# Rotary embedding on the vector engine split into a cosine step and an add step, and overlapped by one unit across the first group's query heads

A Trainium2 kernel in raw Bass, reviewed for correctness before it was run.

## The reference

~~~python
import numpy as np
import jax
import jax.numpy as jnp
def _softmax(x, axis=-1):
    return jax.nn.softmax(x, axis=axis)
def _gelu(x):
    return jax.nn.gelu(x, approximate=True)
def _silu(x):
    return jax.nn.silu(x)
def _sigmoid(x):
    return jax.nn.sigmoid(x)
def _layernorm(x, axis=-1, eps=1e-05):
    m = jnp.mean(x, axis=axis, keepdims=True)
    v = jnp.var(x, axis=axis, keepdims=True)
    return (x - m) / jnp.sqrt(v + eps)
def _scatter_add(tgt, idx, src, axis=0):
    return tgt.at[idx].add(src)
def _segment_sum(src, seg, n):
    return jax.ops.segment_sum(src, seg, n)
kernel_name = 'mk_decoder_preln_d1_seqx_r8_4acd30'
def setup_inputs(seed: int=0):
    np.random.seed(seed)
    _w = jnp.asarray
    def _rec_inputs():
        import jax
        import jax.numpy as jnp
        _rk = jax.random.key(seed)
        x = -0.0003929 + 0.9999 * jax.random.normal(jax.random.fold_in(_rk, 1), (32, 56, 256), jnp.float32)
        _lenS = 56 - jax.random.randint(jax.random.fold_in(_rk, 7), (32,), 0, max(1, 56 // 4) + 1, jnp.int32)
        _lenS2 = 1500 - jax.random.randint(jax.random.fold_in(_rk, 8), (32,), 0, max(1, 1500 // 4) + 1, jnp.int32)
        _ctx_2048P = jax.random.normal(jax.random.fold_in(_rk, 11), (32, 16, 256), jnp.float32)
        _ctx_2048c = jax.random.dirichlet(jax.random.fold_in(_rk, 511), 0.3 * jnp.ones((16,), jnp.float32), (32, 1500))
        _ctx_2048t = jnp.einsum('bsk,bkd->bsd', _ctx_2048c, _ctx_2048P)
        _ctx_2048t = _ctx_2048t * jax.lax.rsqrt(jnp.mean(jnp.square(_ctx_2048t)) + 1e-12) * 0.953939
        ctx_2048 = -0.000514642 + 1.00011 * (_ctx_2048t + 0.3 * jax.random.normal(jax.random.fold_in(_rk, 611), (32, 1500, 256), jnp.float32))
        _validS = jnp.arange(56)[None, :] < _lenS[:, None]
        _validS2 = jnp.arange(1500)[None, :] < _lenS2[:, None]
        _causal = jnp.tril(jnp.ones((56, 56), dtype=bool))
        mask_BxS2_ik0 = jnp.where(jnp.broadcast_to(_validS2[:, :], (32, 1500)), 0, 1).astype(jnp.int32)
        return (x, ctx_2048, mask_BxS2_ik0)
    x, ctx_2048, mask_BxS2_ik0 = _rec_inputs()
    def _L0_attn_setup():
        import jax, jax.numpy as jnp
        import numpy as np
        DIM = 256
        DIM_HEAD = 128
        HEADS = 16
        EPS = 1e-05
        def _rotate_half(t):
            d2 = t.shape[-1] // 2
            x1, x2 = (t[..., :d2], t[..., d2:])
            return jnp.concatenate([-x2, x1], axis=-1)
        def _rotary_pos(n, dim_head, dtype):
            inv_freq = 1.0 / 10000.0 ** (jnp.arange(0, dim_head, 2, dtype=jnp.float32) / dim_head)
            freqs = jnp.arange(n, dtype=jnp.float32)[:, None] * inv_freq[None, :]
            return jnp.concatenate([freqs, freqs], axis=-1).astype(dtype)
        key = jax.random.key(seed)
        ks = jax.random.split(key, 4)
        b, n = (2, 256)
        x = jax.random.normal(ks[0], (b, n, DIM), dtype=jnp.float32)
        gamma = jnp.ones((DIM,), dtype=jnp.float32)
        Wq = jax.random.normal(ks[1], (DIM, HEADS * DIM_HEAD), dtype=jnp.float32) * DIM ** (-0.5)
        Wkv = jax.random.normal(ks[2], (DIM, 2 * DIM_HEAD), dtype=jnp.float32) * DIM ** (-0.5)
        Wo = jax.random.normal(ks[3], (HEADS * DIM_HEAD, DIM), dtype=jnp.float32) * (HEADS * DIM_HEAD) ** (-0.5)
        return {'x': x, 'gamma': gamma, 'Wq': Wq, 'Wkv': Wkv, 'Wo': Wo}
    _L0_attn_all = _L0_attn_setup()
    _L0_attn_in = {k: v for k, v in _L0_attn_all.items() if k in ('gamma', 'Wq', 'Wkv', 'Wo')}
    del _L0_attn_all
    def _L0_xattn_setup():
        import jax, jax.numpy as jnp
        import numpy as np
        import math
        H = 256
        NH = 16
        HD = H // NH
        EPS_LN = 1e-05
        RES_SCALE_MAX = 0.3
        def _nan_clean(x, lim=10000.0):
            return jnp.nan_to_num(x, nan=0.0, posinf=lim, neginf=-lim)
        key = jax.random.key(seed)
        ks = jax.random.split(key, 12)
        B, S, T = (4, 256, 32)
        std = 1.0 / math.sqrt(H)
        return {'hidden_states': jax.random.normal(ks[0], (B, S, H), jnp.float32), 'audio_tokens': jax.random.normal(ks[1], (B, T, H), jnp.float32), 'attention_mask': jax.random.randint(ks[2], (B, T), 0, 2, jnp.int32), 'Wq': jax.random.normal(ks[3], (H, H), jnp.float32) * std, 'bq': jnp.zeros((H,), jnp.float32), 'Wk': jax.random.normal(ks[4], (H, H), jnp.float32) * std, 'bk': jnp.zeros((H,), jnp.float32), 'Wv': jax.random.normal(ks[5], (H, H), jnp.float32) * std, 'bv': jnp.zeros((H,), jnp.float32), 'Wo': jax.random.normal(ks[6], (H, H), jnp.float32) * std, 'bo': jnp.zeros((H,), jnp.float32), 'ln_gamma': jnp.ones((H,), jnp.float32), 'ln_beta': jnp.zeros((H,), jnp.float32), 'residual_scale': jnp.float32(0.05)}
    _L0_xattn_all = _L0_xattn_setup()
    _L0_xattn_in = {k: v for k, v in _L0_xattn_all.items() if k in ('Wq', 'bq', 'Wk', 'bk', 'Wv', 'bv', 'Wo', 'bo', 'ln_gamma', 'ln_beta', 'residual_scale')}
    del _L0_xattn_all
    def _L0_ffn_setup():
        import jax, jax.numpy as jnp
        import numpy as np
        D_MODEL = 256
        HIDDEN = 4 * D_MODEL
        B, S = (2, 512)
        def bit_linear(x, w, b):
            gamma_x = jnp.clip(jnp.max(jnp.abs(x), axis=-1, keepdims=True), 1e-05, None)
            scale_x = 127.0 / gamma_x
            x_dq = jnp.clip(jnp.round(x * scale_x), -128.0, 127.0) / scale_x
            x_ste = x + jax.lax.stop_gradient(x_dq - x)
            gamma_w = jnp.clip(jnp.mean(jnp.abs(w)), 1e-05, None)
            w_dq = jnp.clip(jnp.round(w / gamma_w), -1.0, 1.0) * gamma_w
            w_ste = w + jax.lax.stop_gradient(w_dq - w)
            return jnp.einsum('bsd,hd->bsh', x_ste, w_ste) + b
        key = jax.random.key(seed)
        ks = jax.random.split(key, 7)
        std = 0.02
        return {'x': jax.random.normal(ks[0], (B, S, D_MODEL), dtype=jnp.float32), 'gate_w': jax.random.normal(ks[1], (HIDDEN, D_MODEL), dtype=jnp.float32) * std, 'gate_b': jnp.zeros((HIDDEN,), dtype=jnp.float32), 'val_w': jax.random.normal(ks[2], (HIDDEN, D_MODEL), dtype=jnp.float32) * std, 'val_b': jnp.zeros((HIDDEN,), dtype=jnp.float32), 'out_w': jax.random.normal(ks[3], (D_MODEL, HIDDEN), dtype=jnp.float32) * std, 'out_b': jnp.zeros((D_MODEL,), dtype=jnp.float32)}
    _L0_ffn_all = _L0_ffn_setup()
    _L0_ffn_in = {k: v for k, v in _L0_ffn_all.items() if k in ('gate_w', 'gate_b', 'val_w', 'val_b', 'out_w', 'out_b')}
    del _L0_ffn_all
    return {'x': x, 'ctx_2048': ctx_2048, 'mask_BxS2_ik0': mask_BxS2_ik0, 'L0_attn_gamma': _L0_attn_in['gamma'], 'L0_attn_Wq': _L0_attn_in['Wq'], 'L0_attn_Wkv': _L0_attn_in['Wkv'], 'L0_attn_Wo': _L0_attn_in['Wo'], 'L0_xattn_Wq': _L0_xattn_in['Wq'], 'L0_xattn_bq': _L0_xattn_in['bq'], 'L0_xattn_Wk': _L0_xattn_in['Wk'], 'L0_xattn_bk': _L0_xattn_in['bk'], 'L0_xattn_Wv': _L0_xattn_in['Wv'], 'L0_xattn_bv': _L0_xattn_in['bv'], 'L0_xattn_Wo': _L0_xattn_in['Wo'], 'L0_xattn_bo': _L0_xattn_in['bo'], 'L0_xattn_ln_gamma': _L0_xattn_in['ln_gamma'], 'L0_xattn_ln_beta': _L0_xattn_in['ln_beta'], 'L0_xattn_residual_scale': _L0_xattn_in['residual_scale'], 'L0_ffn_gate_w': _L0_ffn_in['gate_w'], 'L0_ffn_gate_b': _L0_ffn_in['gate_b'], 'L0_ffn_val_w': _L0_ffn_in['val_w'], 'L0_ffn_val_b': _L0_ffn_in['val_b'], 'L0_ffn_out_w': _L0_ffn_in['out_w'], 'L0_ffn_out_b': _L0_ffn_in['out_b']}
def reference(x, ctx_2048, mask_BxS2_ik0, L0_attn_gamma, L0_attn_Wq, L0_attn_Wkv, L0_attn_Wo, L0_xattn_Wq, L0_xattn_bq, L0_xattn_Wk, L0_xattn_bk, L0_xattn_Wv, L0_xattn_bv, L0_xattn_Wo, L0_xattn_bo, L0_xattn_ln_gamma, L0_xattn_ln_beta, L0_xattn_residual_scale, L0_ffn_gate_w, L0_ffn_gate_b, L0_ffn_val_w, L0_ffn_val_b, L0_ffn_out_w, L0_ffn_out_b):
    import jax
    import jax.numpy as jnp
    def _L0_attn_ref(x, gamma, Wq, Wkv, Wo):
        import jax, jax.numpy as jnp
        import numpy as np
        DIM = 256
        DIM_HEAD = 128
        HEADS = 16
        EPS = 1e-05
        def _rotate_half(t):
            d2 = t.shape[-1] // 2
            x1, x2 = (t[..., :d2], t[..., d2:])
            return jnp.concatenate([-x2, x1], axis=-1)
        def _rotary_pos(n, dim_head, dtype):
            inv_freq = 1.0 / 10000.0 ** (jnp.arange(0, dim_head, 2, dtype=jnp.float32) / dim_head)
            freqs = jnp.arange(n, dtype=jnp.float32)[:, None] * inv_freq[None, :]
            return jnp.concatenate([freqs, freqs], axis=-1).astype(dtype)
        b, n, dim = x.shape
        h, dh = (HEADS, DIM_HEAD)
        scale = dh ** (-0.5)
        mu = jnp.mean(x, axis=-1, keepdims=True)
        var = jnp.var(x, axis=-1, keepdims=True)
        xn = (x - mu) * jax.lax.rsqrt(var + EPS) * gamma
        q = (xn @ Wq).reshape(b, n, h, dh).transpose(0, 2, 1, 3)
        kv = xn @ Wkv
        k, v = (kv[..., :dh], kv[..., dh:])
        pos = _rotary_pos(n, dh, x.dtype)
        cos, sin = (jnp.cos(pos), jnp.sin(pos))
        q = q * cos + _rotate_half(q) * sin
        k = k * cos + _rotate_half(k) * sin
        q = q * scale
        sim = jnp.einsum('bhid,bjd->bhij', q, k)
        causal = jnp.triu(jnp.ones((n, n), dtype=bool), k=1)
        neg = -jnp.finfo(sim.dtype).max
        sim = jnp.where(causal, neg, sim)
        sim = sim - jax.lax.stop_gradient(jnp.max(sim, axis=-1, keepdims=True))
        attn = jax.nn.softmax(sim, axis=-1)
        out = jnp.einsum('bhij,bjd->bhid', attn, v)
        out = out.transpose(0, 2, 1, 3).reshape(b, n, h * dh)
        return out @ Wo
    def _L0_xattn_ref(hidden_states, audio_tokens, attention_mask, Wq, bq, Wk, bk, Wv, bv, Wo, bo, ln_gamma, ln_beta, residual_scale):
        import jax, jax.numpy as jnp
        import numpy as np
        import math
        H = 256
        NH = 16
        HD = H // NH
        EPS_LN = 1e-05
        RES_SCALE_MAX = 0.3
        def _nan_clean(x, lim=10000.0):
            return jnp.nan_to_num(x, nan=0.0, posinf=lim, neginf=-lim)
        B, S, _ = hidden_states.shape
        T = audio_tokens.shape[1]
        hs = _nan_clean(hidden_states).astype(jnp.float32)
        at = _nan_clean(audio_tokens).astype(jnp.float32)
        def proj(x, W, b, L):
            y = x @ W.T + b
            return y.reshape(B, L, NH, HD).transpose(0, 2, 1, 3)
        q = _nan_clean(proj(hs, Wq, bq, S))
        k = _nan_clean(proj(at, Wk, bk, T))
        v = _nan_clean(proj(at, Wv, bv, T))
        scale = max(math.sqrt(HD), 1e-08)
        scores = jnp.einsum('bhsd,bhtd->bhst', q, k) / scale
        scores = jnp.clip(scores, -50.0, 50.0)
        scores = jnp.nan_to_num(scores, nan=0.0, posinf=50.0, neginf=-50.0)
        attend = (attention_mask.astype(jnp.float32) > 0.5)[:, None, None, :]
        scores = jnp.where(attend, scores, -10000.0)
        scores = jnp.clip(scores, -50.0, 50.0)
        probs = jax.nn.softmax(scores, axis=-1)
        probs = jnp.nan_to_num(probs, nan=0.0, posinf=1.0, neginf=0.0)
        probs = probs / (probs.sum(axis=-1, keepdims=True) + 1e-08)
        ctx = jnp.einsum('bhst,bhtd->bhsd', probs, v)
        ctx = ctx.transpose(0, 2, 1, 3).reshape(B, S, H)
        delta = _nan_clean(ctx @ Wo.T + bo)
        rs = jnp.clip(residual_scale, 0.0, RES_SCALE_MAX)
        delta = rs * delta
        mu = delta.mean(axis=-1, keepdims=True)
        var = jnp.mean((delta - mu) ** 2, axis=-1, keepdims=True)
        delta = (delta - mu) / jnp.sqrt(var + EPS_LN) * ln_gamma + ln_beta
        return delta
    def _L0_ffn_ref(x, gate_w, gate_b, val_w, val_b, out_w, out_b):
        import jax, jax.numpy as jnp
        import numpy as np
        D_MODEL = 256
        HIDDEN = 4 * D_MODEL
        B, S = (2, 512)
        def bit_linear(x, w, b):
            gamma_x = jnp.clip(jnp.max(jnp.abs(x), axis=-1, keepdims=True), 1e-05, None)
            scale_x = 127.0 / gamma_x
            x_dq = jnp.clip(jnp.round(x * scale_x), -128.0, 127.0) / scale_x
            x_ste = x + jax.lax.stop_gradient(x_dq - x)
            gamma_w = jnp.clip(jnp.mean(jnp.abs(w)), 1e-05, None)
            w_dq = jnp.clip(jnp.round(w / gamma_w), -1.0, 1.0) * gamma_w
            w_ste = w + jax.lax.stop_gradient(w_dq - w)
            return jnp.einsum('bsd,hd->bsh', x_ste, w_ste) + b
        gate = jax.nn.silu(bit_linear(x, gate_w, gate_b))
        val = bit_linear(x, val_w, val_b)
        return bit_linear(gate * val, out_w, out_b)
    x = x + _L0_attn_ref(_layernorm(x, axis=-1), L0_attn_gamma, L0_attn_Wq, L0_attn_Wkv, L0_attn_Wo)
    x = x + _L0_xattn_ref(_layernorm(x, axis=-1), ctx_2048, mask_BxS2_ik0, L0_xattn_Wq, L0_xattn_bq, L0_xattn_Wk, L0_xattn_bk, L0_xattn_Wv, L0_xattn_bv, L0_xattn_Wo, L0_xattn_bo, L0_xattn_ln_gamma, L0_xattn_ln_beta, L0_xattn_residual_scale)
    x = x + _L0_ffn_ref(_layernorm(x, axis=-1), L0_ffn_gate_w, L0_ffn_gate_b, L0_ffn_val_w, L0_ffn_val_b, L0_ffn_out_w, L0_ffn_out_b)
    return x
_drawn_inputs = setup_inputs
def setup_inputs(seed=0):
    import zlib
    import numpy as np
    out = dict(_drawn_inputs(seed))
    spreads = {'L0_attn_gamma': (1.0, 0.2),
     'L0_xattn_bq': (0.0, 0.269),
     'L0_xattn_bk': (0.0, 2.0),
     'L0_xattn_bv': (0.0, 0.1),
     'L0_xattn_bo': (0.0, 0.1),
     'L0_xattn_ln_gamma': (1.0, 0.2),
     'L0_xattn_ln_beta': (0.0, 0.1),
     'L0_ffn_gate_b': (0.0, 0.8),
     'L0_ffn_val_b': (0.0, 0.8),
     'L0_ffn_out_b': (0.0, 0.551)}
    factors = {'L0_ffn_gate_w': 7.683, 'L0_ffn_val_w': 7.478, 'L0_ffn_out_w': 6.798}
    for name, (base, spread) in spreads.items():
        noise = np.random.default_rng([zlib.crc32(name.encode()), seed]).standard_normal(out[name].shape)
        drawn = base * np.exp(spread * noise) if base else spread * noise
        out[name] = jnp.asarray(drawn.astype(out[name].dtype))
    for name, factor in factors.items():
        out[name] = (out[name] * factor).astype(out[name].dtype)
    return out
~~~

## The kernel before

This version passed the check below.

Parts that the change does not touch are left out, as marked.

~~~python
from contextlib import ExitStack
import numpy as np
import concourse.bass as bass
from concourse import mybir
from concourse.alu_op_type import AluOpType as ALU
F32 = mybir.dt.float32
F32R = mybir.dt.float32r
BF16 = mybir.dt.bfloat16
I32 = mybir.dt.int32
ACT = mybir.ActivationFunctionType
X = mybir.AxisListType.X
P = 128
BATCH, S, D = 32, 56, 256
T_CTX = 1500
DC = D // P
ROWS = 2 * S
PAIRS = BATCH // 2
AH, DH = 16, 128
XH, HD = 16, 16
HG, HJ = 4, 4
HR, HE = 4, 2
HID = 4 * D
EPS = 1e-5
GROUP = 4
GROUPS = BATCH // GROUP
GP = GROUP // 2
GR = GROUP * S
AU = AH // 2
SP = 64
RING = 3
TOTALS = (3, 7, 11)
N_EARLY = 11 + 2 * HJ
TILE = 125
CHUNK = 500
CT = CHUNK // TILE
BC = T_CTX // CHUNK
BT = T_CTX // TILE
PC = 2 * BC
PT = 2 * BT
QW = DC * HE * S
NT = PT // 2
BN = BT // 2
GATES = (7, 8)
SWAP = [HD + n % HD for n in range(2 * HD)]
VW = 2 * HD
ROUND = 12582912.0
LIMIT_LO, LIMIT_HI = float(np.exp(-50.0)), float(np.exp(50.0))
# ... lines 48 to 65 left out
def block_a(nc, dram, keep, early):
# ... lines 67 to 69 left out
    with ctx:
        def sb(name, shape, dt=F32):
            return ctx.enter_context(nc.sbuf_tensor(name, shape, dt))
        def sem(name):
            return ctx.enter_context(nc.semaphore(name))
# ... lines 75 to 100 left out
        xn2T = sb("xn2T", [P, DC, ROWS])
        swapped = [sb(f"swapped{n}", [P, 2 * GR]) for n in range(4)]
        by_cos = [sb(f"by_cos{n}", [P, 2 * GR]) for n in range(2)]
        keyT = [sb(f"keyT{n}", [P, GROUP, S]) for n in range(2)]
        values = [sb(f"values{n}", [P, GP, DH]) for n in range(2)]
        qT = [sb(f"qT{n}", [P, AU, GROUP, 2, SP]) for n in range(2)]
        masked = sb("masked", [P, AU, 2, S])
        maxima = sb("maxima", [P, AU, 2])
        probs = sb("probs", [P, AU, 2, SP])
        sums = sb("sums", [P, AU, 2])
        probsT = [sb(f"probsT{n}", [P, AU // 2, 2, S]) for n in range(2)]
        outT = sb("outT", [P, AH, ROWS])
        unit_ps = [ctx.enter_context(nc.psum_tensor(f"unit_ps{n}", [P, 512], F32)) for n in range(RING)]
        score_ps = ctx.enter_context(nc.psum_tensor("a_score_ps", [P, 2, 512], F32))
        turn_ps = ctx.enter_context(nc.psum_tensor("turn_ps", [P, AU // 2, P], F32))
        out_ps = ctx.enter_context(nc.psum_tensor("out_ps", [P, 2, 512], F32))
# ... lines 117 to 127 left out
        wq_in = [sem(f"wq_in{n}") for n in range(4)]
        wo_in = sem("wo_in")
        raw_in = [sem(f"raw_in{n}") for n in range(3)]
        pads_set = sem("pads_set")
        ones_set = sem("ones_set")
        step_a = sem("step_a")
        w_sums = sem("w_sums")
        raw_used = sem("raw_used")
        var_ready = sem("var_ready")
        rstd_ready = sem("rstd_ready")
        normed_ready = sem("normed_ready")
        var2_ready = sem("var2_ready")
        rstd2_ready = sem("rstd2_ready")
        normed2_ready = sem("normed2_ready")
        unit_filled = sem("unit_filled")
        unit_free = [sem(f"unit_free{n}") for n in range(RING)]
        xnT_ready = sem("xnT_ready")
        xn2T_ready = sem("xn2T_ready")
        swap_ready = sem("swap_ready")
        sin_ready = sem("sin_ready")
        rot_ready = sem("rot_ready")
        v_ready = sem("v_ready")
        scores_done = sem("scores_done")
        scores_read = sem("scores_read")
        masked_ready = sem("masked_ready")
        exp_ready = sem("exp_ready")
        probs_ready_a = sem("probs_ready_a")
        probs_turned = sem("probs_turned")
        probsT_ready = sem("probsT_ready")
        pv_done = sem("pv_done")
        outT_ready = sem("outT_ready")
        xq_ready = sem("xq_ready")
        SMALL = 5
        SMALL2 = 2
        W = [(dram["ffn_gate_wT"], "(c p) n -> p c n", gate_q), (dram["ffn_val_wT"], "(c p) n -> p c n", val_q),
             (dram["ffn_out_wT"], "(c p) n -> p c n", out_q)]
        half = AU // 2
        units = [("norm", 0), ("kv", 0)] + [("q", 0, u) for u in range(half)] + [("norm", 1)]
        units += [("q", 0, u) for u in range(half, AU)] + [("kv", 1)]
        for p in range(PAIRS):
            g, j = divmod(p, GP)
            more = [("q", g + 1, AU // 2 * j + k) for k in range(AU // 2)] if g + 1 < GROUPS else []
            units += more[0:1]
            if p >= 2:
                units += [("xq", p - 2)]
            if j and g + 2 < GROUPS:
                units += [("norm", g + 2)]
            units += more[1:2]
            if p in TOTALS:
                units += [("total", TOTALS.index(p))]
            if p:
                units += [("y", p - 1)]
            units += more[2:4]
            if p:
                units += [("norm2", p - 1)]
            if j and g + 2 < GROUPS:
                units += [("kv", g + 2)]
        units += [("xq", PAIRS - 2), ("y", PAIRS - 1), ("norm2", PAIRS - 1), ("xq", PAIRS - 1)]
        UNIT = {name: n for n, name in enumerate(units)}
        ROT = {name: n for n, name in enumerate([name for name in units if name[0] in ("kv", "q")])}
        def bank(name):
            return unit_ps[UNIT[name] % RING]
        def free(name):
            return unit_free[UNIT[name] % RING]
        block = ctx.enter_context(nc.Block())
        @block.sync
        def _(sp):
            x = dram["x"].rearrange("(n r) d -> r n d", r=ROWS)
            w = dram["attn_Wq"].rearrange("(c p) n -> p c n", p=P)
            sp.dma_start(rows[:, 0:2 * GP, :], x[:, 0:2 * GP, :]).then_inc(x_in[0], 16)
            for to, of in ((ident, dram["c_ident"]), (gamma, dram["attn_gamma"])):
                sp.dma_start(to[:, :], of).then_inc(small_in, 16)
            sp.dma_start(w_kv[:, :, :], dram["attn_Wkv"].rearrange("(c p) n -> p c n", p=P)).then_inc(wkv_in, 16)
            for to, of in ((cos, dram["c_cos"]), (sin, dram["c_sin"]), (causal, dram["c_causal"])):
                sp.dma_start(to[:, :], of).then_inc(small_in, 16)
            for n in range(4):
                sp.dma_start(w_q[:, :, 512 * n:512 * n + 512], w[:, :, 512 * n:512 * n + 512]).then_inc(wq_in[n], 16)
            sp.dma_start(rows[:, 2 * GP:PAIRS, :], x[:, 2 * GP:PAIRS, :]).then_inc(x_in[1], 16)
            sp.dma_start(w_o[:, :, :], dram["attn_Wo"].rearrange("(h p) n -> p h n", p=P)).then_inc(wo_in, 16)
            sp.dma_start(w_xq[:, :, :], dram["xattn_WqT"].rearrange("(c p) n -> p c n", p=P)).then_inc(small2_in, 16)
            sp.dma_start(b_xq[:, :], dram["xattn_bq"]).then_inc(small2_in, 16)
            for n, (src, how, _) in enumerate(W):
                if n:
                    sp.wait_ge(raw_used, n)
                c = src.shape[0] // P
                sp.dma_start(w_raw[:, :].rearrange("p (c n) -> p c n", c=c), src.rearrange(how, p=P))\
                  .then_inc(raw_in[n], 16)
                if n == 0:
                    for k, name in enumerate(("xattn_WkT", "xattn_WvT")):
                        sp.dma_start(early.w_f[:, k, :, :], dram[name].rearrange("(c p) n -> p c n", p=P))\
                          .then_inc(early_w_in, 16)
                    sp.wait_ge(early_zero, 2)
                    for to, of in early.loads(dram):
                        sp.dma_start(to, of).then_inc(early_in, 16)
            sp.wait_ge(raw_used, 3)
            for c in range(2):
                sp.dma_start(early.ring(c), context_chunk(dram, c)).then_inc(early_ctx_in[c], 16)
            sp.wait_ge(early_ctx_in[1], 16)
        @block.gpsimd
        def _(pool):
            nc.gpsimd.memset(early.idle[:, :], 0.0).then_inc(idle_set, 1)
            nc.gpsimd.memset(minus_half[:, :], -0.5).then_inc(ones_set, 1)
            for n in range(2):
                nc.gpsimd.memset(xnT[n][:, :, :, S:SP], 0.0).then_inc(pads_set, 1)
            for n in range(2):
                nc.gpsimd.memset(qT[n][:, :, :, :, S:SP], 0.0).then_inc(pads_set, 1)
            nc.gpsimd.memset(probs[:, :, :, S:SP], 0.0).then_inc(pads_set, 1)
            nc.gpsimd.memset(ones[:, :], 1.0).then_inc(ones_set, 1)
            nc.gpsimd.memset(early.b_v[:, :], 0.0).then_inc(early_zero, 1)
            nc.gpsimd.memset(early.w_xo[:, :, :], 0.0).then_inc(early_zero, 1)
            pool.wait_ge(ones_set, 2)
            def sines(name):
                r = ROT[name]
                w = GR if name[0] == "kv" else 2 * GR
                pool.wait_ge(swap_ready, r + 1)
                nc.gpsimd.tensor_tensor(swapped[r % 4][:, 0:w].rearrange("p (n s) -> p n s", s=S),
                                        swapped[r % 4][:, 0:w].rearrange("p (n s) -> p n s", s=S),
                                        sin[:, :].unsqueeze(1).to_broadcast([P, w // S, S]), ALU.mult).then_inc(sin_ready, 1)
            def power(p):
                pool.wait_ge(var2_ready, p + 1)
                nc.gpsimd.tensor_tensor(rstd2[:, p:p + 1], var_eps2[:, p:p + 1], minus_half[:, p:p + 1], ALU.pow)\
                  .then_inc(rstd2_ready, 1)
            def power1(g):
                at = slice(GP * g, GP * g + GP)
                pool.wait_ge(var_ready, g + 1)
                nc.gpsimd.tensor_tensor(rstd[:, at], var_eps[:, at], minus_half[:, at], ALU.pow).then_inc(rstd_ready, 1)
            power1(0)
            pool.wait_ge(small_in, 16 * SMALL)
            sines(("kv", 0))
            power1(1)
            for u in range(AU):
                sines(("q", 0, u))
                if u == half - 1:
                    power1(2)
            sines(("kv", 1))
            for p in range(PAIRS):
                g, j = divmod(p, GP)
                more = [("q", g + 1, AU // 2 * j + k) for k in range(AU // 2)] if g + 1 < GROUPS else []
                for name in more[0:2]:
                    sines(name)
                if j and g + 3 < GROUPS:
                    power1(g + 3)
                if p:
                    power(p - 1)
                if p == PAIRS - 1:
                    early.split_low(nc, pool, early_high)
                    early.spread_queries(nc, pool, queries)
                for name in more[2:4]:
                    sines(name)
                if j and g + 2 < GROUPS:
                    sines(("kv", g + 2))
            power(PAIRS - 1)
        @block.vector
        def _(dve):
            chain = Chain(dve, step_a)
            def norm_stats(first, last):
                for p in range(first, last):
                    chain.inc(nc.vector.bn_stats(stats[:, p, :], rows[:, p, :]))
                chain.wait()
                for p in range(first, last):
                    chain.inc(nc.vector.bn_aggr(moments[:, p, :], stats[:, p, :]))
                chain.wait()
                nc.vector.tensor_scalar(var_eps[:, first:last], moments[:, first:last, 1], 1.0 + EPS, EPS * EPS,
                                        ALU.mult, ALU.add).then_inc(var_ready, 1)
            def norm_rows(g):
                dve.wait_ge(rstd_ready, g + 1)
                for k in range(GP):
                    p = GP * g + k
                    nc.vector.tensor_scalar(normed[g % 2][:, k, :], rows[:, p, :], moments[:, p, 0:1], rstd[:, p:p + 1],
                                            ALU.subtract, ALU.mult).then_inc(normed_ready, 1)
            def rotary(name):
                r, g = ROT[name], name[1]
                w = GR if name[0] == "kv" else 2 * GR
                n = w // S
                def by_row(t):
                    return t.rearrange("p (n s) -> p n s", s=S)
                if name[0] == "kv":
                    dve.wait_ge(v_ready, g + 1)
                else:
                    dve.wait_ge(swap_ready, r + 1)
                chain.inc(nc.vector.tensor_tensor(by_row(by_cos[r % 2][:, 0:w]), by_row(bank(name)[:, 0:w]),
                                                  cos[:, :].unsqueeze(1).to_broadcast([P, n, S]), ALU.mult))
                chain.wait()
                nc.vector.sem_inc(free(name), 1)
                dve.wait_ge(sin_ready, r + 1)
                if name[0] == "kv":
                    dst = keyT[g % 2][:, :, :].rearrange("p b s -> p (b s)")
                    nc.vector.tensor_tensor(dst, by_cos[r % 2][:, 0:w], swapped[r % 4][:, 0:w], ALU.add).then_inc(rot_ready, 1)
                else:
                    dst = qT[g % 2][:, name[2], :, :, 0:S].rearrange("p b h s -> p h b s")
                    nc.vector.tensor_tensor(dst, by_cos[r % 2][:, :].rearrange("p (h b s) -> p h b s", h=2, s=S),
                                            swapped[r % 4][:, :].rearrange("p (h b s) -> p h b s", h=2, s=S),
                                            ALU.add).then_inc(rot_ready, 1)
            def less_max(p):
                dve.wait_ge(scores_done, p + 1)
                chain.inc(nc.vector.tensor_tensor(
                    masked[:, :, :, :].rearrange("p u b s -> p b u s"),
                    score_ps[:, :, 0:AU * S].rearrange("p b (u s) -> p b u s", s=S),
                    causal[:, :].unsqueeze(1).unsqueeze(1).to_broadcast([P, 2, AU, S]), ALU.add))
                chain.wait()
                nc.vector.sem_inc(scores_read, 1)
                chain(nc.vector.tensor_reduce(maxima[:, :, :], masked[:, :, :, :], X, ALU.max))
                nc.vector.tensor_tensor(masked[:, :, :, :], masked[:, :, :, :],
                                        maxima[:, :, :].unsqueeze(3).to_broadcast([P, AU, 2, S]),
                                        ALU.subtract).then_inc(masked_ready, 1)
            def normalise(p):
                dve.wait_ge(exp_ready, p + 1)
                chain(nc.vector.tensor_reduce(sums[:, :, :], probs[:, :, :, 0:S], X, ALU.add))
                chain(nc.vector.reciprocal(sums[:, :, :], sums[:, :, :]))
                nc.vector.tensor_tensor(probs[:, :, :, 0:S], probs[:, :, :, 0:S],
                                        sums[:, :, :].unsqueeze(3).to_broadcast([P, AU, 2, S]),
                                        ALU.mult).then_inc(probs_ready_a, 1)
            def residual(p):
                dve.wait_ge(unit_filled, UNIT[("y", p)] + 1)
                chain(nc.vector.tensor_tensor(rows[:, p, :], bank(("y", p))[0:ROWS, 0:D], rows[:, p, :], ALU.add))
                nc.vector.sem_inc(free(("y", p)), 1)
                chain(nc.vector.bn_stats(stats2[:, p, :], rows[:, p, :]))
                chain(nc.vector.bn_aggr(moments2[:, p, :], stats2[:, p, :]))
                nc.vector.tensor_scalar(var_eps2[:, p:p + 1], moments2[:, p, 1:2], EPS, None, ALU.add).then_inc(var2_ready, 1)
            def norm2_rows(p):
                dve.wait_ge(rstd2_ready, p + 1)
                nc.vector.tensor_scalar(normed2[:, :], rows[:, p, :], moments2[:, p, 0:1], rstd2[:, p:p + 1],
                                        ALU.subtract, ALU.mult).then_inc(normed2_ready, 1)
            def quantise(n, part):
                if part == 0:
                    dve.wait_ge(raw_in[n], 16)
                    nc.vector.tensor_reduce(w_sum[:, n:n + 1], w_raw[:, :], X, ALU.add, apply_absolute_value=True)\
                      .then_inc(w_sums, 1)
                elif part == 1:
                    name = ("total", n)
                    dve.wait_ge(unit_filled, UNIT[name] + 1)
                    chain(nc.vector.tensor_scalar(w_scale[:, n:n + 1], bank(name)[:, 0:1], 1.0 / (D * HID), 1e-5,
                                                  ALU.mult, ALU.max))
                    nc.vector.sem_inc(free(name), 1)
                    chain(nc.vector.reciprocal(w_inv[:, n:n + 1], w_scale[:, n:n + 1]))
                    chain.inc(nc.vector.tensor_scalar(w_raw[:, :], w_raw[:, :], w_inv[:, n:n + 1], ROUND, ALU.mult, ALU.add))
                elif part == 2:
                    chain.wait()
                    chain(nc.vector.tensor_scalar(w_raw[:, :], w_raw[:, :], -ROUND, -1.0, ALU.add, ALU.max))
                    nc.vector.tensor_scalar(W[n][2][:, :, :].rearrange("p c n -> p (c n)"), w_raw[:, :], 1.0, None, ALU.min)\
                      .then_inc(raw_used, 1)
            dve.wait_ge(x_in[0], 16)
            norm_stats(0, GP)
            norm_rows(0)
            dve.wait_ge(small_in, 16 * SMALL)
            dve.wait_ge(pads_set, 5)
            rotary(("kv", 0))
            norm_stats(GP, 2 * GP)
            rotary(("q", 0, 0))
            norm_rows(1)
            for u in range(1, half):
                rotary(("q", 0, u))
            dve.wait_ge(x_in[1], 16)
            norm_stats(2 * GP, 3 * GP)
            for u in range(half, AU):
                rotary(("q", 0, u))
            rotary(("kv", 1))
            for p in range(PAIRS):
                g, j = divmod(p, GP)
                more = [("q", g + 1, AU // 2 * j + k) for k in range(AU // 2)] if g + 1 < GROUPS else []
                less_max(p)
                for name in more[0:1]:
                    rotary(name)
                normalise(p)
                for name in more[1:2]:
                    rotary(name)
                if j == 0 and g + 2 < GROUPS:
                    norm_rows(g + 2)
                if j and g + 3 < GROUPS:
                    norm_stats(GP * (g + 3), GP * (g + 4))
                for n in range(3):
                    if p - TOTALS[n] in (-1, 0, 1):
                        quantise(n, p - TOTALS[n] + 1)
                if p:
                    residual(p - 1)
                for name in more[2:3]:
                    rotary(name)
                if p:
                    norm2_rows(p - 1)
                for name in more[3:4]:
                    rotary(name)
                if j and g + 2 < GROUPS:
                    rotary(("kv", g + 2))
                if p == PAIRS - 1:
                    early.set_up(nc, dve, chain, early_w_high, early_in)
            residual(PAIRS - 1)
            norm2_rows(PAIRS - 1)
        @block.scalar
        def _(act):
            def normed_out(g):
                name = ("norm", g)
                act.wait_ge(unit_filled, UNIT[name] + 1)
                for c in range(DC):
                    nc.scalar.activation(xnT[g % 2][:, c, :, 0:S],
                                         bank(name)[:, c * GR:(c + 1) * GR].rearrange("p (b s) -> p b s", s=S),
                                         ACT.Copy, scale=gamma[:, c:c + 1]).then_inc(xnT_ready, 1)
                act.wait_ge(xnT_ready, DC * (g + 1))
                nc.scalar.sem_inc(free(name), 1)
            def swap(name):
                r = ROT[name]
                w = GR if name[0] == "kv" else 2 * GR
                act.wait_ge(unit_filled, UNIT[name] + 1)
                if r >= 4:
                    act.wait_ge(rot_ready, r - 3)
                nc.scalar.copy(swapped[r % 4][0:64, 0:w], bank(name)[64:128, 0:w])
                ins = nc.scalar.copy(swapped[r % 4][64:128, 0:w], bank(name)[0:64, 0:w])
                ins.then_inc(swap_ready, 1)
                if name[0] == "kv":
                    g = name[1]
                    nc.scalar.copy(values[g % 2][:, :, :].rearrange("p k n -> p (k n)"), bank(name)[:, D:2 * D])\
                      .then_inc(v_ready, 1)
            def exps(p):
                act.wait_ge(masked_ready, p + 1)
                nc.scalar.activation(probs[:, :, :, 0:S], masked[:, :, :, :], ACT.Exp, scale=DH ** -0.5).then_inc(exp_ready, 1)
            def probs_out(p, k):
                act.wait_ge(probs_turned, 2 * p + k + 1)
                nc.scalar.copy(probsT[k][:, :, :, :],
                               turn_ps[:, :, :].rearrange("p u (h s) -> p u h s", h=2)[:, :, :, 0:S]).then_inc(probsT_ready, 1)
            def out_half(p, k, b):
                act.wait_ge(pv_done, 2 * p + k + 1)
                ins = nc.scalar.copy(outT[:, AU * k:AU * (k + 1), b * S:(b + 1) * S],
                                     out_ps[:, b, 0:AU * S].rearrange("p (h s) -> p h s", s=S))
                ins.then_inc(outT_ready, 1)
            def normed2_out(p):
                name = ("norm2", p)
                act.wait_ge(unit_filled, UNIT[name] + 1)
                nc.scalar.copy(xn2T[:, :, :].rearrange("p c s -> p (c s)"), bank(name)[:, 0:DC * ROWS]).then_inc(xn2T_ready, 1)
                act.wait_ge(xn2T_ready, p + 1)
                nc.scalar.sem_inc(free(name), 1)
            def queries_out(p):
                name = ("xq", p)
                act.wait_ge(unit_filled, UNIT[name] + 1)
                for n in range(DC):
                    nc.scalar.activation(queries[:, n, p * ROWS:(p + 1) * ROWS], bank(name)[:, n * ROWS:(n + 1) * ROWS],
                                         ACT.Identity, bias=b_xq[:, n:n + 1]).then_inc(xq_ready, 1)
                act.wait_ge(xq_ready, DC * (p + 1))
                nc.scalar.sem_inc(free(name), 1)
            act.wait_ge(idle_set, 1)
            nc.scalar.copy(table[:, :], early.idle[:, 0:1])
            act.wait_ge(small_in, 16 * SMALL)
            act.wait_ge(pads_set, 5)
            normed_out(0)
            swap(("kv", 0))
            for u in range(AU):
                if u == half:
                    normed_out(1)
                swap(("q", 0, u))
            swap(("kv", 1))
            act.wait_ge(small2_in, 16 * SMALL2)
            for p in range(PAIRS):
                g, j = divmod(p, GP)
                more = [("q", g + 1, AU // 2 * j + k) for k in range(AU // 2)] if g + 1 < GROUPS else []
                for name in more[0:1]:
                    swap(name)
                if p >= 2:
                    queries_out(p - 2)
                exps(p)
                if p == PAIRS - 1:
                    early.split_high(nc, act, early_w_in, early_w_high, early_ctx_in[0], early_high)
                if j and g + 2 < GROUPS:
                    normed_out(g + 2)
                for name in more[1:2]:
                    swap(name)
                probs_out(p, 0)
                for name in more[2:3]:
                    swap(name)
                out_half(p, 0, 0)
                probs_out(p, 1)
                out_half(p, 0, 1)
                for name in more[3:4]:
                    swap(name)
                out_half(p, 1, 0)
                out_half(p, 1, 1)
                if p:
                    normed2_out(p - 1)
                if j and g + 2 < GROUPS:
                    swap(("kv", g + 2))
            queries_out(PAIRS - 2)
            normed2_out(PAIRS - 1)
            queries_out(PAIRS - 1)
        @block.tensor
        def _(pe):
            def begin(name):
                n = UNIT[name]
                if n >= RING:
                    pe.wait_ge(unit_free[n % RING], n // RING)
                return unit_ps[n % RING]
            def norm_turn(g):
                to = begin(("norm", g))
                pe.wait_ge(normed_ready, GP * (g + 1))
                for c in range(DC):
                    for k in range(GP):
                        at = c * GR + k * ROWS
                        ins = nc.tensor.transpose(to[:, at:at + ROWS], normed[g % 2][:, k, c * P:(c + 1) * P],
                                                  ident[0:ROWS, 0:ROWS])
                ins.then_inc(unit_filled, 1)
            def keys_values(g):
                to = begin(("kv", g))
                pe.wait_ge(xnT_ready, DC * (g + 1))
                for c in range(DC):
                    nc.tensor.matmul(to[:, 0:GR].rearrange("p (b s) -> p b s", s=S), w_kv[:, c, 0:DH],
                                     xnT[g % 2][:, c, :, 0:S], start=(c == 0), stop=(c == DC - 1))
                for k in range(GP):
                    for c in range(DC):
                        for b in range(2):
                            ins = nc.tensor.matmul(to[SP * b:SP * b + SP, D + k * DH:D + (k + 1) * DH],
                                                   xnT[g % 2][:, c, 2 * k + b, :], w_kv[:, c, DH:2 * DH],
                                                   start=(c == 0), stop=(c == DC - 1), skip_group_check=True)
                ins.then_inc(unit_filled, 1)
            def heads_q(g, u):
                to = begin(("q", g, u))
                pe.wait_ge(xnT_ready, DC * (g + 1))
                for h in range(2):
                    for c in range(DC):
                        at = (2 * u + h) * DH
                        ins = nc.tensor.matmul(to[:, h * GR:(h + 1) * GR].rearrange("p (b s) -> p b s", s=S),
                                               w_q[:, c, at:at + DH], xnT[g % 2][:, c, :, 0:S],
                                               start=(c == 0), stop=(c == DC - 1))
                ins.then_inc(unit_filled, 1)
            def scores(p):
                g, j = divmod(p, GP)
                pe.wait_ge(rot_ready, ROT[("kv", g)] + 1)
                if p:
                    pe.wait_ge(scores_read, p)
                for u in range(AU):
                    pe.wait_ge(rot_ready, ROT[("q", g, u)] + 1)
                    for b in range(2):
                        for h in range(2):
# ... lines 556 to 559 left out
            def turn(p, k):
                if k == 0:
                    pe.wait_ge(probs_ready_a, p + 1)
                if 2 * p + k:
                    pe.wait_ge(probsT_ready, 2 * p + k)
                for u in range(AU // 2):
                    ins = nc.tensor.transpose(turn_ps[:, u, :],
                                              probs[:, AU // 2 * k + u, :, :].rearrange("p b s -> p (b s)"), ident[:, :])
                ins.then_inc(probs_turned, 1)
            def out_heads(p, k):
# ... lines 570 to 574 left out
                for b in range(2):
                    ins = nc.tensor.matmul(out_ps[:, b, 0:AU * S], values[g % 2][SP * b:SP * b + SP, j, :],
                                           probsT[k][SP * b:SP * b + SP, :, :, :].rearrange("p u h s -> p (u h s)"),
                                           start=True, stop=True)
# ... lines 579 to 619 left out
            keys_values(0)
            for u in range(AU):
                if u == half:
                    norm_turn(1)
# ... lines 624 to 627 left out
            for p in range(PAIRS):
                g, j = divmod(p, GP)
                more = [AU // 2 * j + k for k in range(AU // 2)] if g + 1 < GROUPS else []
                scores(p)
                for u in more[0:1]:
# ... lines 633 to 648 left out
                turn(p, 0)
                for u in more[2:3] if p else ():
                    heads_q(g + 1, u)
                if p == 0 or not more:
                    spare(score_bank, 2)
                out_heads(p, 0)
                turn(p, 1)
                for u in more[3:4] if p else ():
                    heads_q(g + 1, u)
                if p == 0 or not more:
# ... lines 659 to 752 left out
def block_b(nc, dram, out, keep, early):
    rows, queries, gate_q, val_q, out_q, w_scale = keep
    ctx = ExitStack()
    with ctx:
        def sb(name, shape, dt=F32):
            return ctx.enter_context(nc.sbuf_tensor(name, shape, dt))
        def sem(name):
            return ctx.enter_context(nc.semaphore(name))
# ... lines 761 to 791 left out
        score_ps = ctx.enter_context(nc.psum_tensor("score_ps", [P, HR, 512], F32))
        proj_ps = [ctx.enter_context(nc.psum_tensor(f"proj_ps{n}", [P, 512], F32)) for n in range(2)]
        sum_ps = ctx.enter_context(nc.psum_tensor("sum_ps", [P, HG, S], F32))
        side_ps = ctx.enter_context(nc.psum_tensor("side_ps", [P, 512], F32))
# ... lines 796 to 822 left out
        LAST = PAIRS - 1
        SIDES = 8
        def wait_chunk(eng, ring, load_n):
            loads = load_n - 1 if ring < 2 else load_n
            if loads:
                eng.wait_ge(ctx_in[ring], 16 * loads)
        def up_ps(p, n):
            return score_ps[0:ROWS, n - 2, :] if p == LAST else side_ps[0:ROWS, :]
        block = ctx.enter_context(nc.Block())
        @block.sync
# ... lines 833 to 940 left out
        def _(dve):
# ... lines 942 to 968 left out
            def tail_steps(p, first):
# ... lines 970 to 990 left out
                def quantise(k, src, dst):
# ... lines 992 to 995 left out
                    chain(nc.vector.tensor_scalar(src, src, quant[:, k:k + 1], ROUND, ALU.mult, ALU.add))
                    for n in ((0, 1) if k == 0 else (2,)):
                        chain.inc(nc.vector.tensor_scalar(dequant[:, n:n + 1], amax[:, k:k + 1], 1.0 / 127.0,
                                                          w_scale[0:ROWS, n:n + 1], ALU.mult, ALU.mult))
                    nc.vector.tensor_scalar(dst, src, -ROUND, None, ALU.add).then_inc(xq_ready if k == 0 else hq_ready, 1)
                def quantise_rows():
                    dve.wait_ge(rstd_ready, 2 * p + 2)
# ... lines 1003 to 1047 left out
            TAIL = 2 + 4 + 2 + 1 + 7 + 2 + 4 + 6
            def body(i, first, last):
                tail = {} if first else tail_steps(i - 1, False)
                for t in range(NT):
                    c, half = divmod(t, 2)
# ... lines 1053 to 1083 left out
        def _(pe):
            def piece(x, p, r, cold=False):
# ... lines 1086 to 1091 left out
                if p < 2:
                    terms = [(w_h, high), (w_h, low), (w_l, high)]
                    for n, (w, part) in enumerate(terms):
                        for k in range(DC):
                            ins = nc.tensor.matmul(proj_ps[p][:, 0:CHUNK], w[:, 0, k, p * P:(p + 1) * P],
                                                   part[r][:, k, :], start=(n == 0 and k == 0),
                                                   stop=(n == 2 and k == DC - 1))
                else:
                    terms = [(high, w_h), (high, w_l), (low, w_h)]
                    for q in range(2):
# ... lines 1102 to 1148 left out
            def tail_steps(p):
# ... lines 1150 to 1161 left out
                def up(n, w, k):
                    if p == LAST:
                        pe.wait_ge(exps_ready, NT * PAIRS)
                        pe.wait_ge(side_read, SIDES * p + 2)
                    else:
                        side(p, n, side_read, SIDES * p + 2)
                    for c in range(DC):
# ... lines 1169 to 1187 left out
            def body(i, first, last):
                tail = {} if first else tail_steps(i - 1)
                for t in range(NT):
                    c, half = divmod(t, 2)
# ... lines 1192 to 1227 left out
def build(nc, dram, out):
    ctx = ExitStack()
    with ctx:
        def sb(name, shape, dt=F32):
            return ctx.enter_context(nc.sbuf_tensor(name, shape, dt))
# ... lines 1233 to 1251 left out
def kernel(x, ctx_2048, mask_BxS2_ik0, L0_attn_gamma, L0_attn_Wq, L0_attn_Wkv, L0_attn_Wo, L0_xattn_Wq, L0_xattn_bq,
# ... lines 1253 to 1274 left out
    dram = {name: nc.dram_tensor(f"in_{name}", v.shape, mybir.dt.from_np(v.dtype), kind="ExternalInput").ap()
            for name, v in arrays.items()}
    out = nc.dram_tensor("out", (BATCH * S, D), F32, kind="ExternalOutput").ap()
# ... lines 1278 to 1281 left out
~~~

## The change

`rotary` becomes two helpers. `cosines` multiplies the projected bank by the cosine table and frees the bank, and `rotated` waits for the sine product and adds the two halves into `keyT` or `qT`. In the prologue the vector engine now runs the cosine step of query unit `u` before the add of unit `u - 1`. The wait for GpSimd's sine product is thus covered by useful work, and PSUM banks return to the tensor engine sooner. The main loop keeps the old order through a `rotary` wrapper.

~~~diff
--- before.py
+++ after.py
@@ -294,9 +294,9 @@
                 for k in range(GP):
                     p = GP * g + k
                     nc.vector.tensor_scalar(normed[g % 2][:, k, :], rows[:, p, :], moments[:, p, 0:1], rstd[:, p:p + 1],
                                             ALU.subtract, ALU.mult).then_inc(normed_ready, 1)
-            def rotary(name):
+            def cosines(name):
                 r, g = ROT[name], name[1]
                 w = GR if name[0] == "kv" else 2 * GR
                 n = w // S
                 def by_row(t):
@@ -308,8 +308,11 @@
                 chain.inc(nc.vector.tensor_tensor(by_row(by_cos[r % 2][:, 0:w]), by_row(bank(name)[:, 0:w]),
                                                   cos[:, :].unsqueeze(1).to_broadcast([P, n, S]), ALU.mult))
                 chain.wait()
                 nc.vector.sem_inc(free(name), 1)
+            def rotated(name):
+                r, g = ROT[name], name[1]
+                w = GR if name[0] == "kv" else 2 * GR
                 dve.wait_ge(sin_ready, r + 1)
                 if name[0] == "kv":
                     dst = keyT[g % 2][:, :, :].rearrange("p b s -> p (b s)")
                     nc.vector.tensor_tensor(dst, by_cos[r % 2][:, 0:w], swapped[r % 4][:, 0:w], ALU.add).then_inc(rot_ready, 1)
@@ -317,8 +320,11 @@
                     dst = qT[g % 2][:, name[2], :, :, 0:S].rearrange("p b h s -> p h b s")
                     nc.vector.tensor_tensor(dst, by_cos[r % 2][:, :].rearrange("p (h b s) -> p h b s", h=2, s=S),
                                             swapped[r % 4][:, :].rearrange("p (h b s) -> p h b s", h=2, s=S),
                                             ALU.add).then_inc(rot_ready, 1)
+            def rotary(name):
+                cosines(name)
+                rotated(name)
             def less_max(p):
                 dve.wait_ge(scores_done, p + 1)
                 chain.inc(nc.vector.tensor_tensor(
                     masked[:, :, :, :].rearrange("p u b s -> p b u s"),
@@ -372,16 +378,19 @@
             dve.wait_ge(small_in, 16 * SMALL)
             dve.wait_ge(pads_set, 5)
             rotary(("kv", 0))
             norm_stats(GP, 2 * GP)
-            rotary(("q", 0, 0))
+            cosines(("q", 0, 0))
             norm_rows(1)
             for u in range(1, half):
-                rotary(("q", 0, u))
+                cosines(("q", 0, u))
+                rotated(("q", 0, u - 1))
             dve.wait_ge(x_in[1], 16)
             norm_stats(2 * GP, 3 * GP)
             for u in range(half, AU):
-                rotary(("q", 0, u))
+                cosines(("q", 0, u))
+                rotated(("q", 0, u - 1))
+            rotated(("q", 0, AU - 1))
             rotary(("kv", 1))
             for p in range(PAIRS):
                 g, j = divmod(p, GP)
                 more = [("q", g + 1, AU // 2 * j + k) for k in range(AU // 2)] if g + 1 < GROUPS else []
~~~

## The check

The check is the build for the chip, then a run in the instruction-level simulator with its race detector on. The run must end, and the outputs must be finite and agree with the reference within bounds. The ways it can end:

A. it passes
B. a data race: two accesses to the same memory (SBUF, PSUM or DRAM) that nothing orders, a PSUM bank conflict among them
C. a semaphore race: a wait that different increments can meet, or an increment or clear that is not ordered with a wait and can change what the wait sees
D. deadlock or hang: instructions wait on each other for ever, whether the build finds the cycle, the simulator stops, or the run times out
E. NaN or inf turns up in an output or on the way
F. wrong values: finite, but they differ from the reference by more than the check allows
G. a read of memory that was never written or still holds another tile's data, or an access out of bounds
H. the build refuses the kernel: no space, an operand or instruction that the hardware rules do not allow, or a check of the builder such as low-precision accumulation
I. the chip stops the program with an error

## The review, before the run

**Numbering.** `ROT` gives kv0 = 0, q(0,0)…q(0,7) = 1…8 and kv1 = 9. `by_cos` has two buffers, chosen by `r % 2`. `swapped` has four.

**`by_cos`, the riskiest buffer.** The vector engine both writes and reads it.
- Before the change the order was cos(r), `chain.wait()`, add(r), cos(r+1), `chain.wait()`, add(r+1), cos(r+2).
- The wait inside cos(r+1) followed add(r) in program order. Engine completion is in order; `swap` relies on that by incrementing only on its second copy. So add(r) had finished reading `by_cos[r % 2]` before cos(r+2) overwrote it.
- The new prologue order is cos(1), cos(2), add(1), cos(3), add(2), cos(4), and so on.
- Add(1) reads `by_cos[1]`. The next vector instruction, cos(3), writes `by_cos[1]`.
- The last `chain.wait()` before cos(3) belongs to cos(2), which was issued before add(1). It says nothing about add(1).
- Add(1) increments only `rot_ready`, and the vector engine never waits on that.
- The only indirect path is `act.wait_ge(rot_ready, r - 3)` in `swap`, then `dve.wait_ge(swap_ready, r + 1)`. For r = 3 the wait is skipped because `r >= 4` is false. For r = 5 it covers rotations 0 and 1, while rotation 3 is the one needed.
- The pattern repeats for r = 3…8. It recurs at kv1 (r = 9), where add(7) read `by_cos[1]` and only add(8) lies in between.

A lag of one unit therefore needs a third buffer, or a wait on `rot_ready >= r - 1` before the multiply in `cosines`. On silicon an in-order stream probably reads ahead of the next instruction's writes, so values are unlikely to change. "VectorE: DVE Perf Modes" in the Trainium skill warns only about same-engine read-after-write. Whether the detector exempts write-after-read on one engine is not settled by the code. The earlier two-buffer rotation on a purely serial path suggests such a pair was being kept apart. The visible vector code shows no other adjacent reuse of this kind.

**Read-after-write on `by_cos`.** Safe: each `cosines` waits on its chain before the matching `rotated` is issued.

**`swapped`.** Safe: `swap(r)` waits for `rot_ready` of r−3, so add(r−4) is done. `sines` and `rotated` still wait for `r + 1` in `ROT` order.

**PSUM ring.** Safe: `free(name)` is still incremented after `chain.wait()`, and after `swap_ready` or `v_ready`. Unit 5 (q3) needs q0 freed, unit 6 (norm1) needs q1, unit 8 needs q3 and unit 11 needs q5. All are freed in `cosines`, no later than before. Increments per bank keep their order, because fill n needs unit n−3 freed.

**Deadlock.** None found.
- `cosines` of r needs swap(r), which needs add(r−4). That add is issued before cos(r), so the chain goes backwards.
- `norm_rows(1)` needs `power1(1)`, which follows `sines(("kv", 0))` and the second `norm_stats`. Both come earlier.
- `power1(2)` follows the sines of q3 and needs the third `norm_stats`. The vector engine reaches that after add(q2), which does not depend on `power1(2)`.
- Add(q3) comes after cos(q4), and its sine product precedes `power1(2)`.

**Counts.** Safe: the prologue still makes ten `rot_ready` increments in `ROT` order. u = 0 is added in the first loop, u = 3 on the second loop's first trip, and u = 7 by the explicit `rotated(("q", 0, AU - 1))`. kv1 follows. `step_a` increments and waits are unchanged.

**Shapes, numerics and uninitialised reads.** `rotated` recomputes `w` and `g`, and its `n` is not needed. Operands are identical, the `qT` pads still wait on `pads_set`, and no arithmetic changes. Values should match if the run ends.

**Least trusted place.** `cosines(("q", 0, u))` directly before `rotated(("q", 0, u - 1))`, against two `by_cos` buffers.

Chances: A 40%, B 54%, C 1%, D 2%, E 0.5%, F 1%, G 0.5%, H 0.5%, I 0.5%.

Forecast: B

## The result

The version failed with a data race.

~~~text
RaceCondition: Single-core race (core 0)
WRITE(by_cos1) without proper synchronization with prior op READ(by_cos1) which is DVE instruction #19, but this WRITE is only synchronized with DVE instructions through #18.
Prior Instruction I-352 : DVE TensorTensor wait:S[sin_ready]>=2 out=[dt.float32@qT0_set:[[4096, 128], [64, 2], [128, 4], [1, 56]]] in=[dt.float32@by_cos1_set:[[448, 128], [1, 448]], dt.float32@swapped1_set:[[448, 128], [1, 448]]] op=AluOpType.add  update:S[rot_ready]++1
Current Instruction I-354 : DVE TensorTensor wait:S[swap_ready]>=4 out=[dt.float32@by_cos1_set:[[448, 128], [1, 448]]] in=[dt.float32@unit_ps1_set:[[512, 128], [1, 448]], dt.float32@cos_set:[[56, 128], [0, 8], [1, 56]]] op=AluOpType.mult  update:S[step_a]++1
~~~

## The repair

A later version passed the same check. Against the failing version:

~~~diff
--- before.py
+++ after.py
@@ -299,18 +299,20 @@
                 r, g = ROT[name], name[1]
                 w = GR if name[0] == "kv" else 2 * GR
                 n = w // S
                 def by_row(t):
                     return t.rearrange("p (n s) -> p n s", s=S)
                 if name[0] == "kv":
                     dve.wait_ge(v_ready, g + 1)
                 else:
                     dve.wait_ge(swap_ready, r + 1)
+                if r >= 2:
+                    dve.wait_ge(rot_ready, r - 1)
                 chain.inc(nc.vector.tensor_tensor(by_row(by_cos[r % 2][:, 0:w]), by_row(bank(name)[:, 0:w]),
                                                   cos[:, :].unsqueeze(1).to_broadcast([P, n, S]), ALU.mult))
                 chain.wait()
                 nc.vector.sem_inc(free(name), 1)
             def rotated(name):
                 r, g = ROT[name], name[1]
                 w = GR if name[0] == "kv" else 2 * GR
                 dve.wait_ge(sin_ready, r + 1)
                 if name[0] == "kv":
~~~

## Why

**Fault.** `by_cos` has two buffers, picked by `r % 2`, and the vector engine is both writer and reader. The change reorders the prologue to

`cosines(("q", 0, u))`
`rotated(("q", 0, u - 1))`

In rotation numbers (kv0 is 0, the query units are 1 to 8), the order becomes cos(1), cos(2), add(1), cos(3), add(2), cos(4). Add(1) reads `by_cos[1]`, and the next vector operation, cos(3), writes `by_cos[1]`.

**How the message arises.** The prior instruction waits `sin_ready>=2`. `rotated` waits for `r + 1`, so this is add(1). The current one waits `swap_ready>=4`, so it is cos(3), unit ("q", 0, 2). That is entry 4 of `units`, so it sits in bank 4 % 3 = 1, as `unit_ps1` shows.

The vector operations can be counted, leaving out waits and `sem_inc`:
- `norm_stats(0, GP)` is #1 to #5, and `norm_rows(0)` is #6 and #7.
- `rotary(("kv", 0))` is #8 and #9.
- The second `norm_stats` is #10 to #14.
- cos(1) is #15, and `norm_rows(1)` is #16 and #17.
- cos(2) is #18, add(1) is #19, and cos(3) follows.

The last `chain.wait()` before cos(3) belongs to cos(2), #18. This matches "only synchronized with DVE instructions through #18", with the read being #19.

No other engine supplies the missing order. `swap` for r = 3 skips its `rot_ready` wait because `if r >= 4` is false. In the printed code the tensor engine's fill of unit 4 waits for the release of unit 1 (kv0), which comes after cos(0), and for `xnT_ready` of group 0; neither depends on add(1).

**Why the old order passed.** There, add(r) was followed by cos(r+1) and its `chain.wait()`, and then cos(r+2). The wait came on an instruction issued after the read, so the read was covered. Delaying the add by one unit put it after that wait. Two buffers were enough because of this incidental wait.

**The repair.** Its only addition is

`if r >= 2:`
`dve.wait_ge(rot_ready, r - 1)`

in `cosines`, before the multiply. Each add increments `rot_ready` once, on one engine and in `ROT` order. A value of r − 1 therefore means rotations 0 to r − 2 are done, and r − 2 is the last reader of `by_cos[r % 2]`. For r = 3 the wait is for 2, which includes add(1).

This is a cure: the write now waits for completion of the exact read it would overwrite. It cannot deadlock in the prologue, because add(r − 2) is issued before cos(r) there. In the main loop, where `rotary` keeps the old order, the awaited adds also come earlier in the stream.

The line also covers a place the run did not report. For kv1 (r = 9) the last reader of `by_cos[1]` is add(7). It is issued after the chain wait of cos(8), and only add(8) lies between. `swap` for r = 9 waits only for `rot_ready` 6. The repaired code waits for 8.

By the same counting a third `by_cos` buffer would also order the reuse: the chain wait of cos(r − 1) follows add(r − 3). That is not run, and the space for it is not checked.

**Not settled.** No timing is shown, so the overlap left after the repair is unknown; for r = 3, 4, 6, 7 and 8, cos(r) now waits for the add directly before it. Whether values would have come out wrong is not shown either, because the check stopped at the race.

## On a chip

Harm on a chip is not shown. The Trainium skill's page "VectorE: DVE Perf Modes" measures stale data for a read after a write between two instructions of that engine with no semaphore. It gives no measurement or guarantee for a write after a read between two instructions. Both instructions walk the buffer in ascending order, which may protect this pair, but that is an inference and nothing to rely on.

## The review in hindsight

The forecast was right, and so was the cause. One detail was too wide: "r = 3…8" includes r = 5, where `norm_stats(2 * GP, 3 * GP)` runs between add(3) and cos(5), and its chain waits cover that read. The deciding step was "The last `chain.wait()` before cos(3) belongs to cos(2), which was issued before add(1)", closed by noting that add(1) increments only `rot_ready`, "and the vector engine never waits on that". The tool reported exactly that pair. The review also ruled out the indirect path through `swap` with numbers and named a remedy, a wait on `rot_ready >= r - 1`, which is the line the repair added.

The margin was thin, with 40% on a pass, because it left open whether the detector exempts a write after a read on one engine. Nothing printed before the run settled that. The chain waits in the passing version show that reads after writes on one engine were being ordered, which leaned the same way without settling the case of a write after a read.

## What to carry to other kernels

When a software pipeline delays a consumer by one step, recount the buffers: a two-deep rotation that was safe serially may have relied on a wait that used to come after the consumer and now comes before it. For each reuse within one engine that completes in order, check that a wait before the write covers an instruction issued no earlier than the last read, or that an explicit drain stands between the read and the write. The race detector of this check demands that order between two instructions of one vector engine too. Here a wait on `rot_ready` supplied it, because one engine increments that count once per add and in order; the value to wait for is the last reader's index plus one.
